# Per-head mean of squares done as one fp32 matmul, with its hand-offs and block order rearranged on TensorE, ScalarE and GpSimd

A Trainium2 kernel in raw Bass, reviewed for correctness before it was run.

## The reference

~~~python
import numpy as np
import jax
import jax.numpy as jnp
def _softmax(x, axis=-1):
    return jax.nn.softmax(x, axis=axis)
def _gelu(x):
    return jax.nn.gelu(x, approximate=True)
def _silu(x):
    return jax.nn.silu(x)
def _sigmoid(x):
    return jax.nn.sigmoid(x)
def _layernorm(x, axis=-1, eps=1e-05):
    m = jnp.mean(x, axis=axis, keepdims=True)
    v = jnp.var(x, axis=axis, keepdims=True)
    return (x - m) / jnp.sqrt(v + eps)
def _scatter_add(tgt, idx, src, axis=0):
    return tgt.at[idx].add(src)
def _segment_sum(src, seg, n):
    return jax.ops.segment_sum(src, seg, n)
kernel_name = 'mk_prb_d1_jaxref_r8_6e9a6e'
def setup_inputs(seed: int=0):
    np.random.seed(seed)
    _w = jnp.asarray
    def _L0_attn_setup():
        import jax, jax.numpy as jnp
        import numpy as np
        H = 16
        CHUNK = 64
        EPS = 1e-05
        def _forward(x, wq, wk, wv, wo, fq1_w, fq1_b, fq2_w, fq2_b, fk1_w, fk1_b, fk2_w, fk2_b, norm_w):
            B, L, D = x.shape
            dk = D // H
            def proj(w):
                return (x @ w.T).reshape(B, L, H, dk).transpose(0, 2, 1, 3)
            q, k, v = (proj(wq), proj(wk), proj(wv))
            q = (q @ fq1_w.T + fq1_b) * (q @ fq2_w.T + fq2_b)
            k = (k @ fk1_w.T + fk1_b) * (k @ fk2_w.T + fk2_b)
            scale = dk ** (-0.5)
            n = L // CHUNK
            qc = q.reshape(B, H, n, CHUNK, dk) * scale
            kc = k.reshape(B, H, n, CHUNK, dk)
            vc = v.reshape(B, H, n, CHUNK, dk)
            kv = jnp.einsum('bhncd,bhnce->bhnde', kc, vc)
            kv = jnp.cumsum(kv, axis=2)
            kv = jnp.concatenate([jnp.zeros_like(kv[:, :, :1]), kv[:, :, :-1]], axis=2)
            inter = jnp.einsum('bhncd,bhnde->bhnce', qc, kv)
            s = jnp.einsum('bhncd,bhnmd->bhncm', qc, kc)
            mask = jnp.tril(jnp.ones((CHUNK, CHUNK), bool))
            s = jnp.where(mask, s, 0.0)
            intra = jnp.einsum('bhncm,bhnmd->bhncd', s, vc)
            o = (inter + intra).reshape(B, H, L, dk)
            o = o * jax.lax.rsqrt(jnp.mean(o * o, axis=-1, keepdims=True) + EPS) * norm_w
            o = o.transpose(0, 2, 1, 3).reshape(B, L, D)
            return o @ wo.T
        key = jax.random.key(seed)
        ks = jax.random.split(key, 16)
        B, L, D = (2, 512, 256)
        dk = D // H
        g = 2 ** (-2.5)
        def xav(k, n):
            lim = g * np.sqrt(6.0 / (2 * n))
            return jax.random.uniform(k, (n, n), jnp.float32, -lim, lim)
        return {'x': jax.random.normal(ks[0], (B, L, D), jnp.float32), 'wq': xav(ks[1], D), 'wk': xav(ks[2], D), 'wv': xav(ks[3], D), 'wo': xav(ks[4], D), 'fq1_w': xav(ks[5], dk), 'fq1_b': jnp.zeros((dk,), jnp.float32), 'fq2_w': xav(ks[6], dk), 'fq2_b': jnp.zeros((dk,), jnp.float32), 'fk1_w': xav(ks[7], dk), 'fk1_b': jnp.zeros((dk,), jnp.float32), 'fk2_w': xav(ks[8], dk), 'fk2_b': jnp.zeros((dk,), jnp.float32), 'norm_w': jnp.ones((dk,), jnp.float32)}
    _L0_attn_in = _L0_attn_setup()
    def _L0_ffn_setup():
        import jax, jax.numpy as jnp
        import numpy as np
        TOP_P = 0.9
        S, B, H, I, E = (256, 4, 256, 512, 8)
        def _top_p_weights(probs, top_p):
            order = jnp.argsort(-probs, axis=-1)
            sp = jnp.take_along_axis(probs, order, axis=-1)
            cum = jnp.cumsum(sp, axis=-1)
            exceed = cum > top_p
            first_idx = jnp.argmax(exceed, axis=-1)
            first = jnp.arange(probs.shape[-1])[None, :] == first_idx[:, None]
            keep = ~exceed | first
            kept = jnp.where(keep, sp, 0.0)
            t_idx = jnp.arange(probs.shape[0])[:, None]
            return jnp.zeros_like(probs).at[t_idx, order].set(kept)
        key = jax.random.key(seed)
        ks = jax.random.split(key, 5)
        scale = 0.02
        return {'hidden_states': jax.random.normal(ks[0], (S, B, H), dtype=jnp.float32), 'router_w': jax.random.normal(ks[1], (E, H), dtype=jnp.float32) * scale, 'gate_w': jax.random.normal(ks[2], (E, I, H), dtype=jnp.float32) * scale, 'up_w': jax.random.normal(ks[3], (E, I, H), dtype=jnp.float32) * scale, 'down_w': jax.random.normal(ks[4], (E, H, I), dtype=jnp.float32) * scale}
    _L0_ffn_in = _L0_ffn_setup()
    _d = {'L0_attn_x': _L0_attn_in['x'], 'L0_attn_wq': _L0_attn_in['wq'], 'L0_attn_wk': _L0_attn_in['wk'], 'L0_attn_wv': _L0_attn_in['wv'], 'L0_attn_wo': _L0_attn_in['wo'], 'L0_attn_fq1_w': _L0_attn_in['fq1_w'], 'L0_attn_fq1_b': _L0_attn_in['fq1_b'], 'L0_attn_fq2_w': _L0_attn_in['fq2_w'], 'L0_attn_fq2_b': _L0_attn_in['fq2_b'], 'L0_attn_fk1_w': _L0_attn_in['fk1_w'], 'L0_attn_fk1_b': _L0_attn_in['fk1_b'], 'L0_attn_fk2_w': _L0_attn_in['fk2_w'], 'L0_attn_fk2_b': _L0_attn_in['fk2_b'], 'L0_attn_norm_w': _L0_attn_in['norm_w'], 'L0_ffn_router_w': _L0_ffn_in['router_w'], 'L0_ffn_gate_w': _L0_ffn_in['gate_w'], 'L0_ffn_up_w': _L0_ffn_in['up_w'], 'L0_ffn_down_w': _L0_ffn_in['down_w']}
    _x0 = _d['L0_attn_x']
    _d['L0_attn_x'] = jax.random.normal(jax.random.fold_in(jax.random.key(seed), 1), (16, 256, 256), dtype=_x0.dtype)
    del _x0
    return _d
def reference(L0_attn_x, L0_attn_wq, L0_attn_wk, L0_attn_wv, L0_attn_wo, L0_attn_fq1_w, L0_attn_fq1_b, L0_attn_fq2_w, L0_attn_fq2_b, L0_attn_fk1_w, L0_attn_fk1_b, L0_attn_fk2_w, L0_attn_fk2_b, L0_attn_norm_w, L0_ffn_router_w, L0_ffn_gate_w, L0_ffn_up_w, L0_ffn_down_w):
    def _L0_attn_ref(x, wq, wk, wv, wo, fq1_w, fq1_b, fq2_w, fq2_b, fk1_w, fk1_b, fk2_w, fk2_b, norm_w):
        import jax, jax.numpy as jnp
        import numpy as np
        H = 16
        CHUNK = 64
        EPS = 1e-05
        def _forward(x, wq, wk, wv, wo, fq1_w, fq1_b, fq2_w, fq2_b, fk1_w, fk1_b, fk2_w, fk2_b, norm_w):
            B, L, D = x.shape
            dk = D // H
            def proj(w):
                return (x @ w.T).reshape(B, L, H, dk).transpose(0, 2, 1, 3)
            q, k, v = (proj(wq), proj(wk), proj(wv))
            q = (q @ fq1_w.T + fq1_b) * (q @ fq2_w.T + fq2_b)
            k = (k @ fk1_w.T + fk1_b) * (k @ fk2_w.T + fk2_b)
            scale = dk ** (-0.5)
            n = L // CHUNK
            qc = q.reshape(B, H, n, CHUNK, dk) * scale
            kc = k.reshape(B, H, n, CHUNK, dk)
            vc = v.reshape(B, H, n, CHUNK, dk)
            kv = jnp.einsum('bhncd,bhnce->bhnde', kc, vc)
            kv = jnp.cumsum(kv, axis=2)
            kv = jnp.concatenate([jnp.zeros_like(kv[:, :, :1]), kv[:, :, :-1]], axis=2)
            inter = jnp.einsum('bhncd,bhnde->bhnce', qc, kv)
            s = jnp.einsum('bhncd,bhnmd->bhncm', qc, kc)
            mask = jnp.tril(jnp.ones((CHUNK, CHUNK), bool))
            s = jnp.where(mask, s, 0.0)
            intra = jnp.einsum('bhncm,bhnmd->bhncd', s, vc)
            o = (inter + intra).reshape(B, H, L, dk)
            o = o * jax.lax.rsqrt(jnp.mean(o * o, axis=-1, keepdims=True) + EPS) * norm_w
            o = o.transpose(0, 2, 1, 3).reshape(B, L, D)
            return o @ wo.T
        return _forward(x, wq, wk, wv, wo, fq1_w, fq1_b, fq2_w, fq2_b, fk1_w, fk1_b, fk2_w, fk2_b, norm_w)
    def _L0_ffn_ref(hidden_states, router_w, gate_w, up_w, down_w):
        import jax, jax.numpy as jnp
        import numpy as np
        TOP_P = 0.9
        S, B, H, I, E = (256, 4, 256, 512, 8)
        def _top_p_weights(probs, top_p):
            order = jnp.argsort(-probs, axis=-1)
            sp = jnp.take_along_axis(probs, order, axis=-1)
            cum = jnp.cumsum(sp, axis=-1)
            exceed = cum > top_p
            first_idx = jnp.argmax(exceed, axis=-1)
            first = jnp.arange(probs.shape[-1])[None, :] == first_idx[:, None]
            keep = ~exceed | first
            kept = jnp.where(keep, sp, 0.0)
            t_idx = jnp.arange(probs.shape[0])[:, None]
            return jnp.zeros_like(probs).at[t_idx, order].set(kept)
        s, b, h = hidden_states.shape
        x = hidden_states.reshape(-1, h)
        probs = jax.nn.softmax(x @ router_w.T, axis=-1)
        w = _top_p_weights(probs, TOP_P)
        out = jnp.zeros_like(x)
        n_exp = router_w.shape[0]
        for e in range(n_exp):
            g = jax.nn.silu(x @ gate_w[e].T)
            u = x @ up_w[e].T
            y = g * u @ down_w[e].T
            out = out + y * w[:, e:e + 1]
        return out.reshape(s, b, h)
    x = L0_attn_x
    xn = _layernorm(x, axis=-1)
    x = x + _L0_attn_ref(xn, L0_attn_wq, L0_attn_wk, L0_attn_wv, L0_attn_wo, L0_attn_fq1_w, L0_attn_fq1_b, L0_attn_fq2_w, L0_attn_fq2_b, L0_attn_fk1_w, L0_attn_fk1_b, L0_attn_fk2_w, L0_attn_fk2_b, L0_attn_norm_w) + _L0_ffn_ref(xn, L0_ffn_router_w, L0_ffn_gate_w, L0_ffn_up_w, L0_ffn_down_w)
    return x
_drawn_inputs = setup_inputs
def setup_inputs(seed=0):
    import zlib
    import numpy as np
    out = dict(_drawn_inputs(seed))
    spreads = {'L0_attn_fq1_b': (0.0, 0.8),
     'L0_attn_fq2_b': (0.0, 0.78),
     'L0_attn_fk1_b': (0.0, 0.698),
     'L0_attn_fk2_b': (0.0, 0.8),
     'L0_attn_norm_w': (1.0, 0.6)}
    factors = {'L0_attn_wq': 8.0,
     'L0_attn_wk': 7.375,
     'L0_attn_wv': 5.176,
     'L0_attn_wo': 5.184,
     'L0_attn_fq1_w': 7.765,
     'L0_attn_fq2_w': 8.0,
     'L0_attn_fk1_w': 8.0,
     'L0_attn_fk2_w': 7.218,
     'L0_ffn_router_w': 8.0,
     'L0_ffn_gate_w': 6.546,
     'L0_ffn_up_w': 6.46,
     'L0_ffn_down_w': 6.469}
    for name, (base, spread) in spreads.items():
        noise = np.random.default_rng([zlib.crc32(name.encode()), seed]).standard_normal(out[name].shape)
        drawn = base * np.exp(spread * noise) if base else spread * noise
        out[name] = jnp.asarray(drawn.astype(out[name].dtype))
    for name, factor in factors.items():
        out[name] = (out[name] * factor).astype(out[name].dtype)
    return out
~~~

## The kernel before

This version passed the check below.

Parts that the change does not touch are left out, as marked.

~~~python
from contextlib import ExitStack
import concourse.bass as bass
from concourse import mybir
from concourse.alu_op_type import AluOpType as ALU
F32 = mybir.dt.float32
F32R = mybir.dt.float32r
BF16 = mybir.dt.bfloat16
I32 = mybir.dt.int32
U32 = mybir.dt.uint32
ACT = mybir.ActivationFunctionType
X_AXIS = mybir.AxisListType.X
P = 128
NT = 4096
D = 256
KC = D // P
BLK = 512
NBLK = NT // BLK
TT = BLK // P
DK = 16
HH = P // DK
PAIRS = HH // 2
NE = 8
NI = 512
IC = NI // P
TOP_P = 0.9
LN_EPS = 1e-5
RMS_EPS = 1e-5
AUG = D + NE
FT = 256
SUB = FT // P
MAX_TILES = NT // FT
WE = KC * NI * 2 + IC * D
PIECES = 4
PW = WE // PIECES
NGROUP = 2 * 2 * PAIRS
NS = 2
LAG = 2
DMA = 16
# ... lines 39 to 61 left out
def build(nc, x, wqk_nat, small, wvr, wo, wffn, out):
    ctx = ExitStack()
    with ctx:
        def sb(name, shape, dt=F32):
            return ctx.enter_context(nc.sbuf_tensor(name, shape, dt))
        def ps(name, shape, dt=F32):
            return ctx.enter_context(nc.psum_tensor(name, shape, dt))
        def sem(name):
            return ctx.enter_context(nc.semaphore(name))
        x_blk = x.rearrange("(s t p) d -> s p t d", t=TT, p=P)
        out_blk = out.rearrange("(s t p) d -> s p t d", t=TT, p=P)
        table = nc.dram_tensor("gather_table", [NT, AUG], F32, kind="Internal").ap()
        table_blk = table.rearrange("(s t p) d -> s p t d", t=TT, p=P)
        ident = sb("ident", [P, P])
        head_mask = sb("head_mask", [P, HH, DK])
        head_mean = sb("head_mean", [P, P], F32R)
        causal = sb("causal", [P, P])
        before = sb("before", [P, P], BF16)
        ones_bf = sb("ones_bf", [P, P], BF16)
        lo_iota = sb("lo_iota", [P, P])
        hi_iota = sb("hi_iota", [P, NT // P])
        part = sb("part", [P, 1])
        lower_e = sb("lower_e", [P, NE, NE])
        parity = sb("parity", [P, 2])
        parity_b = sb("parity_b", [P, 2])
        eps = sb("eps", [P, 1])
        bq2 = sb("bq2", [P, 1])
        smalls = sb("smalls", [P, 4 * DK + 5])
        wqk_hi = sb("wqk_hi", [P, 4, KC, D], F32R)
        wqk_lo = sb("wqk_lo", [P, 4, KC, D], F32R)
        wvr_hi = sb("wvr_hi", [P, KC, AUG], F32R)
# ... lines 93 to 106 left out
        def sb1(name, shape, dt=F32):
            return ph1.enter_context(nc.sbuf_tensor(name, shape, dt))
# ... lines 109 to 156 left out
        def sb2(name, shape, dt=F32):
            return ph2.enter_context(nc.sbuf_tensor(name, shape, dt))
# ... lines 159 to 170 left out
        w_tok = sb2("w_tok", [P, (NE * MAX_TILES + 1) * SUB * NE])
        A = [ps(f"A{i}", [P, 512]) for i in range(4)]
        S = [ps(f"S{i}", [P, 512]) for i in range(2)]
        k_banks = [(A[0], A[2]), (A[3], A[0])]
        q_banks = [(A[1], A[3]), (A[2], A[1])]
        values_banks = [A[0], A[1], A[2], A[3]]
        kt_banks = [A[0], A[3]]
        wo_banks = [A[2], A[1]]
        rank_bank = idx_bank = A[0]
        ms_bank = A[1]
        xt_banks = [A[2], A[0]]
        scores_banks = S
        O = [ps(f"O{i}", [P, 512]) for i in range(2)]
        names = ("small_in vo_in natural masks counts feat_ok fused_ps fused_ok split_ok setup_dve setup_act "
                 "x_in xn_ok xt_ps xhi_ok xlo_ok lg_ok proj_ps t2_ok qk_ok v_ps v_ok kf_ok kt_ps kt_ok kv_ps kv_ok "
                 "s_ps s_ok pv_ps sqhi_ok sq_ok ms_ps ro_ok var_ok rs0_ok ln_x_ok ln_o_ok on_ok onhi_ok onlo_ok wo_ps xr_in yout_free y_ok "
                 "ls_ok ex_ok sel_ok rank_ps rank_ok slot_ok lo_ok oh_ok idx_ps idx_ok w_ok table_in "
                 "dve_step pool_step act_step tab_ok w_in wsplit "
                 "gi_step gathered xg_free ghi_ok glo_ok gu_ps silu_ok h_free hhi_ok hlo_ok y_ps ya_ok yd_ok "
                 "wt_ok scattered pool_gate dve_gate pe_gate act_gate whi_ok")
        sems = {n: sem(n) for n in names.split()}
        (small_in, vo_in, natural, masks, counts, feat_ok, fused_ps, fused_ok, split_ok, setup_dve, setup_act,
         x_in, xn_ok, xt_ps, xhi_ok, xlo_ok, lg_ok, proj_ps, t2_ok, qk_ok, v_ps, v_ok, kf_ok, kt_ps, kt_ok, kv_ps, kv_ok,
         s_ps, s_ok, pv_ps, sqhi_ok, sq_ok, ms_ps, ro_ok, var_ok, rs0_ok, ln_x_ok, ln_o_ok, on_ok, onhi_ok, onlo_ok, wo_ps, xr_in, yout_free, y_ok,
         ls_ok, ex_ok, sel_ok, rank_ps, rank_ok, slot_ok, lo_ok, oh_ok, idx_ps, idx_ok, w_ok, table_in,
         dve_step, pool_step, act_step, tab_ok, w_in, wsplit,
         gi_step, gathered, xg_free, ghi_ok, glo_ok, gu_ps, silu_ok, h_free, hhi_ok, hlo_ok, y_ps, ya_ok, yd_ok,
         wt_ok, scattered, pool_gate, dve_gate, pe_gate, act_gate, whi_ok) = [sems[n] for n in names.split()]
        nat = w_raw[:, 0:2 * KC * D].rearrange("p (m c k) -> p m c k", m=2, c=KC)
        wvr_raw = w_raw[:, 2 * KC * D:2 * KC * D + KC * AUG].rearrange("p (c k) -> p c k", c=KC)
        wo_raw = w_raw[:, 2 * KC * D + KC * AUG:3 * KC * D + KC * AUG].rearrange("p (c k) -> p c k", c=KC)
        down0 = 2 * KC * NI
        def bank_gu(ic):
            return (A[1], A[2], A[3], S[0])[ic]
        block = ctx.enter_context(nc.Block())
        @block.sync
        def _(sp):
            sp.dma_start(xa[:, :, :], x_blk[0]).then_inc(x_in, DMA)
            sp.dma_start(smalls[:, :], small).then_inc(small_in, DMA)
            sp.dma_start(nat, wqk_nat).then_inc(natural, DMA)
            sp.dma_start(wvr_raw, wvr).then_inc(vo_in, DMA)
            sp.dma_start(wo_raw, wo).then_inc(vo_in, DMA)
            sp.wait_ge(split_ok, 2)
            sp.dma_start(w_raw[:, :], wffn[0]).then_inc(w_in, DMA)
            sp.wait_ge(xn_ok, 1)
            sp.dma_start(xa[:, :, :], x_blk[1]).then_inc(x_in, DMA)
            def first_half(s, first, more):
                if not first:
                    sp.wait_ge(y_ok, 2 * s)
                    sp.dma_start(xr[:, :, :], x_blk[s - 1]).then_inc(xr_in, DMA)
                sp.wait_ge(w_ok, s + 1)
                sp.dma_start(table_blk[s], xna[:, :, :]).then_inc(table_in, DMA)
                if not first:
                    sp.wait_ge(y_ok, 2 * s + 2)
                    sp.dma_start(out_blk[s - 1], yout[:, :, :]).then_inc(yout_free, DMA)
                if more:
                    sp.wait_ge(xn_ok, s + 2)
                    sp.dma_start(xa[:, :, :], x_blk[s + 2]).then_inc(x_in, DMA)
            def next_weights(e):
                sp.wait_ge(wsplit, PIECES * e)
                sp.dma_start(w_raw[:, :], wffn[e]).then_inc(w_in, DMA)
            first_half(0, True, True)
            with sp.Fori(0, NBLK - 3) as s:
                first_half(s + 1, False, True)
            first_half(NBLK - 2, False, False)
            first_half(NBLK - 1, False, False)
            sp.wait_ge(y_ok, 2 * NBLK)
            sp.dma_start(xr[:, :, :], x_blk[NBLK - 1]).then_inc(xr_in, DMA)
            next_weights(1)
            sp.wait_ge(y_ok, 2 * NBLK + 2)
            sp.dma_start(out_blk[NBLK - 1], yout[:, :, :]).then_inc(yout_free, DMA)
            for e in range(2, NE):
                next_weights(e)
        @block.gpsimd
        def _(pool):
            g = nc.gpsimd
            g.memset(ident[:, :], 0.0).then_inc(pool_step, 1)
            g.memset(head_mask[:, :, :], 1.0).then_inc(pool_step, 1)
            g.memset(causal[:, :], 1.0).then_inc(pool_step, 1)
            g.memset(before[:, :], 1.0).then_inc(pool_step, 1)
            g.memset(lower_e[:, :, :], 1.0).then_inc(pool_step, 1)
            pool.wait_ge(pool_step, 5)
            g.affine_select(out=ident[:, :], in_=ident[:, :], compare_op=ALU.not_equal, fill=1.0,
                            base=0, pattern=[[-1, P]], channel_multiplier=1).then_inc(pool_step, 1)
            g.affine_select(out=head_mask[:, :, :], in_=head_mask[:, :, :], compare_op=ALU.is_ge, fill=0.0,
                            base=0, pattern=[[-DK, HH], [0, DK]], channel_multiplier=1).then_inc(pool_step, 1)
            g.affine_select(out=causal[:, :], in_=causal[:, :], compare_op=ALU.is_ge, fill=0.0,
                            base=0, pattern=[[1, P]], channel_multiplier=-1).then_inc(pool_step, 1)
            g.affine_select(out=before[:, :], in_=before[:, :], compare_op=ALU.is_ge, fill=0.0,
                            base=-1, pattern=[[1, P]], channel_multiplier=-1).then_inc(pool_step, 1)
            g.affine_select(out=lower_e[:, :, :], in_=lower_e[:, :, :], compare_op=ALU.is_ge, fill=0.0,
                            base=-1, pattern=[[1, NE], [-1, NE]], channel_multiplier=0).then_inc(pool_step, 1)
            pool.wait_ge(pool_step, 10)
            g.affine_select(out=head_mask[:, :, :], in_=head_mask[:, :, :], compare_op=ALU.is_ge, fill=0.0,
                            base=DK - 1, pattern=[[DK, HH], [0, DK]], channel_multiplier=-1).then_inc(pool_step, 1)
            pool.wait_ge(pool_step, 11)
            g.tensor_scalar(head_mean[:, :], head_mask[:, :, :].rearrange("p h d -> p (h d)"), 1.0 / DK, None,
                            ALU.mult).then_inc(masks, 1)
# ... lines 269 to 280 left out
            g.memset(vz[:, :, :, :, :], 0.0).then_inc(counts, 1)
            g.memset(yout[:, 0, 0:1], 0.0).then_inc(yout_free, DMA)
            def first_keys(s, half):
                pool.wait_ge(qk_ok, 6 * s + (2, 6)[half])
                first = [kz[:, half, par, :].rearrange("p (b c m) -> p b c m", b=2, c=2)[:, :, 0, :]
                         for par in range(2)]
                g.tensor_tensor(kf[:, half, :, :], first[0], first[1], ALU.add).then_inc(kf_ok, 1)
            def outputs_low(s, half):
                pool.wait_ge(onhi_ok, 2 * s + half + 1)
                g.tensor_tensor(on_lo[:, half, :], on[:, half, :], on_hi[:, half, :].bitcast(F32),
                                ALU.subtract).then_inc(onlo_ok, 1)
            def low_piece(par, c0):
                whi = w_hi[par][:, bass.ds(c0, PW)]
                g.tensor_tensor(w_lo[par][:, bass.ds(c0, PW)], w_raw[:, bass.ds(c0, PW)], whi.bitcast(F32),
                                ALU.subtract).then_inc(wsplit, 1)
            def add_rows():
                for sub in range(SUB):
                    pool.indirect_dma_start(
                        out=out, out_offset=bass.IndirectOffsetOnAxis(ap=s_idx[:, sub:sub + 1], axis=0),
                        in_=ybuf[:, sub, :], in_offset=None, compute_op=ALU.add).then_inc(scattered, DMA)
            def add_zeros(n):
                if n == 0:
                    pool.wait_ge(xn_ok, NBLK)
                    pool.wait_ge(yout_free, 2 * DMA)
                    g.iota(s_idx[:, :], pattern=[[P, SUB]], base=0, channel_multiplier=1).then_inc(pool_step, 1)
                    g.memset(ybuf[:, :, :], 0.0).then_inc(pool_step, 1)
                    pool.wait_ge(pool_step, 13)
                else:
                    pool.wait_ge(scattered, n * (SUB * DMA))
                add_rows()
            def squares_low(s, half):
                pool.wait_ge(sqhi_ok, 2 * s + half + 1)
                g.tensor_tensor(on_lo[:, half, :], sq[:, half, :], on_hi[:, half, :].bitcast(F32),
                                ALU.subtract).then_inc(sq_ok, 1)
            def first_half(s, first, last):
                if not first:
                    squares_low(s - 1, 1)
                    outputs_low(s - 1, 0)
                    outputs_low(s - 1, 1)
                first_keys(s, 1)
                if last:
                    for piece in range(PIECES):
                        pool.wait_ge(whi_ok, piece + 1)
                        low_piece(0, piece * PW)
                    add_zeros(0)
            def second_half(s, last):
                squares_low(s, 0)
                if not last:
                    first_keys(s + 1, 0)
            first_keys(0, 0)
            first_half(0, True, False)
            with pool.Fori(0, NBLK - 2) as s:
                second_half(s, False)
                first_half(s + 1, False, False)
            second_half(NBLK - 2, False)
            first_half(NBLK - 1, False, True)
            second_half(NBLK - 1, True)
            add_zeros(1)
            squares_low(NBLK - 1, 1)
            outputs_low(NBLK - 1, 0)
            outputs_low(NBLK - 1, 1)
            add_zeros(2)
            step = pool.alloc_register("pool_steps")
            pool.reg_mov(step, 13)
            def link(ins):
                ins.then_inc(pool_step, 1)
                pool.wait_ge(pool_step, pool.snap(step) + 1)
                pool.reg_add(step, step, 1)
                pool.sem_inc(pool_gate, 1)
            pool.wait_ge(tab_ok, 1)
            pool.wait_ge(table_in, DMA * NBLK)
            done = pool.alloc_register("tiles_done")
            col1 = pool.alloc_register("col1")
            col2 = pool.alloc_register("col2")
            pieces = pool.alloc_register("pieces")
# ... lines 356 to 358 left out
            def gather(col):
                n = pool.snap(done)
                pool.wait_ge(xg_free, n + 1)
                pool.wait_ge(wt_ok, n + 1)
                pool.sem_inc(pool_gate, 1)
                link(g.tensor_copy(g_idx[:, :], idx_all[:, bass.ds(col, SUB)]))
                for sub in range(SUB):
                    pool.indirect_dma_start(
                        out=xg[:, sub, :], out_offset=None, in_=table,
                        in_offset=bass.IndirectOffsetOnAxis(ap=g_idx[:, sub:sub + 1], axis=0)).then_inc(gathered, DMA)
            def scatter():
                pool.wait_ge(yout_free, DMA * (NBLK + 1))
                n = pool.snap(done)
                pool.wait_ge(ya_ok, n + 1)
                pool.wait_ge(yd_ok, n + 1)
                pool.wait_ge(scattered, (n + 1) * (SUB * DMA))
                pool.sem_inc(pool_gate, 1)
# ... lines 376 to 421 left out
        def _(act):
            a = nc.scalar
            a.preload_act_table_set("natural_log_exp_and_others")
            def token_rstd(s):
                act.wait_ge(var_ok, s + 1)
                a.activation(ln_x[:, :], var_eps[:, :], ACT.Ln).then_inc(ln_x_ok, 1)
                act.wait_ge(ln_x_ok, s + 1)
                a.activation(rstd_x[:, :], ln_x[:, :], ACT.Exp, scale=-0.5).then_inc(rs0_ok, 1)
            def head_rstd(s, half):
                act.wait_ge(ms_ps, 2 * s + half + 1)
                a.activation(ln_o[:, half, :], ms_bank[:, :], ACT.Ln, bias=eps[:, 0:1]).then_inc(ln_o_ok, 1)
                act.wait_ge(ln_o_ok, 2 * s + half + 1)
                a.activation(rstd_o[:, half, :], ln_o[:, half, :], ACT.Exp, scale=-0.5).then_inc(ro_ok, 1)
            def heads_hi(s, half):
                act.wait_ge(on_ok, 2 * s + half + 1)
                a.activation(on_hi[:, half, :], on[:, half, :], ACT.Copy).then_inc(onhi_ok, 1)
            def front(s, banks=xt_banks):
                for c in range(KC):
                    act.wait_ge(xt_ps, KC * s + c + 1)
                    a.activation(xT_hi[:, c, :], banks[c][:, :], ACT.Copy).then_inc(xhi_ok, 1)
            def one_hot_tokens(s):
                act.wait_ge(slot_ok, s + 1)
                a.activation(oh_rhs[:, :, 0, :], oh_hi[:, :, :], ACT.Copy, scale=part[:, 0:1])
                for t in range(TT):
                    e = slice(t * NE, (t + 1) * NE)
                    last = a.activation(oh_rhs[:, e, 1, :], oh_hi[:, e, :], ACT.Copy, scale=tile_no[:, t:t + 1])
                last.then_inc(oh_ok, 1)
            def keys2(s, half):
                act.wait_ge(proj_ps, 4 * s + (1, 4)[half])
                for par in range(2):
                    a.activation(t2k[:, half, par, :], k_banks[half][1][:, :], ACT.Identity, bias=parity_b[:, par:par + 1],
                                 scale=parity[:, par:par + 1]).then_inc(t2_ok, 1)
            def queries2(s, half):
                act.wait_ge(proj_ps, 4 * s + half + 2)
                a.activation(t2q[:, half, :], q_banks[half][1][:, :], ACT.Identity, bias=bq2[:, 0:1],
                             scale=DK ** -0.5).then_inc(t2_ok, 1)
            def high_piece(par, c0):
                a.activation(w_hi[par][:, bass.ds(c0, PW)], w_raw[:, bass.ds(c0, PW)], ACT.Copy).then_inc(whi_ok, 1)
            def values_out(s, t):
                act.wait_ge(v_ps, TT * s + (1, 4, 2, 3)[t])
                a.activation(vz[:, t, :, 0:4:3, :], values_banks[t][:, 0:D].rearrange("p (g e d) -> p g e d", e=2, d=DK),
                             ACT.Copy).then_inc(v_ok, 1)
            def keys_by_token(s, half):
                act.wait_ge(kt_ps, 2 * s + half + 1)
                a.activation(k_tok[:, half, :, :].rearrange("p b m -> p (b m)"), kt_banks[half][:, 0:2 * P],
                             ACT.Copy).then_inc(kt_ok, 1)
            def squares(s, half, first=False):
                act.wait_ge(pv_ps, NGROUP * s + NGROUP // 2 * (half + 1))
                a.activation(sq[:, half, :], O[half][:, :], ACT.Square).then_inc(act_step, 1)
                if half == 0 and not first:
                    act.wait_ge(wo_ps, 2 * s)
                act.wait_ge(act_step, 2 * s + half + 1)
                a.activation(on_hi[:, half, :], sq[:, half, :], ACT.Copy).then_inc(sqhi_ok, 1)
            def first_half(s, first, last):
                if not first:
                    squares(s - 1, 1)
                values_out(s, 0)
                values_out(s, 2)
                if not first:
                    head_rstd(s - 1, 1)
                    heads_hi(s - 1, 1)
                values_out(s, 3)
                values_out(s, 1)
                keys_by_token(s, 0)
                act.wait_ge(ls_ok, s + 1)
                a.activation(ex[:, :, :], ls[:, :, :], ACT.Exp).then_inc(ex_ok, 1)
                if not last:
                    token_rstd(s + 1)
                if not first:
                    one_hot_tokens(s - 1)
                queries2(s, 1)
                keys2(s, 1)
                if last:
                    act.wait_ge(w_in, DMA)
                    for piece in range(PIECES):
                        high_piece(0, piece * PW)
                keys_by_token(s, 1)
                squares(s, 0, first)
            def second_half(s, last):
                if not last:
                    front(s + 1)
                head_rstd(s, 0)
                if not last:
                    keys2(s + 1, 0)
                    queries2(s + 1, 0)
                heads_hi(s, 0)
            token_rstd(0)
            for f in range(4):
                if f == 2:
                    front(0, S)
                act.wait_ge(fused_ps, f + 1)
                a.activation(wqk_hi[:, f, :, :].rearrange("p c n -> p (c n)"), A[f][:, :], ACT.Copy).then_inc(setup_act, 1)
            act.wait_ge(setup_dve, 1)
            act.wait_ge(counts, 1)
# ... lines 516 to 533 left out
            def tokens_hi(n):
                act.wait_ge(xg_free, n + 2)
                a.activation(gT_hi[:, :, :].rearrange("p c t -> p (c t)"), A[0][:, :], ACT.Copy).then_inc(ghi_ok, 1)
            tokens_hi(0)
            tiles = TileCounts(act, n_tiles)
            with act.Fori(0, NE // 2) as ep:
                for par in range(2):
# ... lines 541 to 547 left out
                    def next_weights():
                        act.wait_ge(yd_ok, act.snap(done) + 2)
                        act.wait_ge(w_in, (ep * 2 + (par + 2)) * DMA)
                        act.sem_inc(act_gate, 1)
                    with act.Fori(0, n) as j:
# ... lines 553 to 558 left out
                        for ic in range(IC):
                            act.wait_ge(gu_ps, t * IC + (ic + 1))
                            a.activation(sg[:, ic, :], bank_gu(ic)[:, 0:FT], ACT.Silu).then_inc(silu_ok, 1)
                            act.wait_ge(h_free, t * IC + (ic + 1 + IC))
                            a.activation(h_hi[:, ic, :], h[:, ic, :], ACT.Copy).then_inc(hhi_ok, 1)
                        tokens_hi(t + 1)
                        act.wait_ge(y_ps, t * SUB + 1)
                        act.wait_ge(scattered, (t + 3) * (SUB * DMA))
                        a.activation(ybuf[:, 0, :], O[0][:, 0:D], ACT.Copy,
                                     scale=w_tok[:, bass.ds(t * (SUB * NE) + (ep * 2 + par), 1)]).then_inc(ya_ok, 1)
                        act.reg_add(done, done, 1)
                    with act.If(n < PIECES):
# ... lines 571 to 578 left out
        def _(dve):
# ... lines 580 to 844 left out
            with dve.Fori(0, NE // 2) as ep:
                for par in range(2):
                    n = tiles.now()
                    tiles.load_next(ep * 2 + (par + 1))
                    with dve.Fori(0, n):
                        t = dve.snap(done, min_val=0, max_val=NE * MAX_TILES - 1)
                        for ic in range(IC):
                            dve.wait_ge(silu_ok, t * IC + (ic + 1))
                            v.tensor_tensor(h[:, ic, :], sg[:, ic, :], bank_gu(ic)[:, FT:2 * FT], ALU.mult).then_inc(h_free, 1)
                            dve.wait_ge(hhi_ok, t * IC + (ic + 1))
                            v.tensor_tensor(h_lo[:, ic, :], h[:, ic, :], h_hi[:, ic, :].bitcast(F32),
                                            ALU.subtract).then_inc(hlo_ok, 1)
                        tokens_lo(t + 1)
                        dve.wait_ge(y_ps, t * SUB + 2)
                        dve.wait_ge(scattered, (t + 3) * (SUB * DMA))
                        v.tensor_scalar(ybuf[:, 1, :], O[1][:, 0:D],
                                        w_tok[:, bass.ds(t * (SUB * NE) + (NE + par) + ep * 2, 1)], None,
                                        ALU.mult).then_inc(yd_ok, 1)
                        dve.reg_add(done, done, 1)
                    tiles.step()
        @block.tensor
        def _(pe):
# ... lines 867 to 876 left out
            def project(bank, f, half):
# ... lines 878 to 880 left out
                return last
            def values_logits(s, t):
                tok = slice(t * P, (t + 1) * P)
                for c in range(KC):
                    o = product(values_banks[t][:, 0:AUG], xT_hi[:, c, tok], xT_lo[:, c, tok],
                                wvr_hi[:, c, :], wvr_lo[:, c, :], KC, c)
                o.then_inc(v_ps, 1)
            def scores(s, i):
                half, chunk, g = group(i)
# ... lines 890 to 892 left out
                for n in range(4):
                    t, par = n // 2 * 2 + chunk, n % 2
                    tok = slice(t * P, (t + 1) * P)
                    last = mm(scores_banks[i % NS][:, n * P:(n + 1) * P], kz[rows, half, par, tok], q[rows, half, tok],
                              start=True, stop=True, tile_position=(32 * g, 0))
                last.then_inc(s_ps, 1)
            def values(s, i, first=False):
                half, chunk, g = group(i)
                if i % (NGROUP // 2) == 0 and not first:
                    pe.wait_ge(on_ok, 2 * s - 1 + half)
                if i == 0:
                    pe.wait_ge(v_ok, TT * s + 2)
                if i == PAIRS:
                    pe.wait_ge(v_ok, TT * s + TT)
                if chunk == 1 and g == 0:
                    pe.wait_ge(kv_ok, 2 * s + half + 1)
                    for b in range(2):
                        second = slice((2 * b + 1) * P, (2 * b + 2) * P)
                        mm(O[half][:, second], kv[:, half, b, :], q[:, half, second], start=False, stop=True,
                           skip_group_check=True)
                pe.wait_ge(s_ok, NGROUP * s + i + 1)
                for n in range(4):
                    t, par = n // 2 * 2 + chunk, n % 2
                    w = vz[:, t, half * PAIRS + g, 2 * par:2 * par + 2, :].rearrange("p a d -> p (a d)")
                    last = mm(O[half][32 * g:32 * g + 32, t * P:(t + 1) * P], w, s_sb[:, i % NS, n, :],
                              start=(chunk == 0 and n == 0), stop=True, skip_group_check=True, tile_position=(0, 32 * g))
                last.then_inc(pv_ps, 1)
            def mean_squares(s, half):
                pe.wait_ge(sq_ok, 2 * s + half + 1)
                mm(ms_bank[:, :], head_mean[:, :], on_hi[:, half, :], start=True, stop=False)
                mm(ms_bank[:, :], head_mean[:, :], on_lo[:, half, :], start=False, stop=True).then_inc(ms_ps, 1)
            def slot_tokens(s):
                pe.wait_ge(oh_ok, s + 1)
                pe.wait_ge(lo_ok, s + 1)
                for e in range(NE):
                    for t in range(TT):
                        n = t * NE + e
                        o = mm(idx_bank[:, e * 64:(e + 1) * 64], oh_lo[:, n, :],
                               oh_rhs[:, n, :, :].rearrange("p a n -> p (a n)"), start=(t == 0), stop=(t == TT - 1))
                o.then_inc(idx_ps, 1)
            def output_projection(s, i):
                pe.wait_ge(onlo_ok, 2 * s + 2)
                for t in (2 * i, 2 * i + 1):
                    tok = slice(t * P, (t + 1) * P)
                    for half in range(2):
                        o = product(wo_banks[i][:, t % 2 * D:(t % 2 + 1) * D], on_hi[:, half, tok], on_lo[:, half, tok],
                                    wo_hi[:, half, :], wo_lo[:, half, :], 2, half)
                o.then_inc(wo_ps, 1)
            def keys_by_token(s, half):
                pe.wait_ge(kf_ok, 2 * s + half + 1)
# ... lines 943 to 950 left out
                o.then_inc(kv_ps, 1)
            def ranks(s):
                pe.wait_ge(sel_ok, s + 1)
                chosen = sel[:, :, :].rearrange("p t e -> p (t e)")
                mm(rank_bank[:, 0:TT * NE], before[:, :], chosen, start=True, stop=True)
                mm(rank_bank[:, TT * NE:2 * TT * NE], ones_bf[:, :], chosen, start=True, stop=True).then_inc(rank_ps, 1)
            def first_half(s, first):
                pe.wait_ge(qk_ok, 6 * s + 2)
                if first:
                    pe.wait_ge(split_ok, 2)
                values_logits(s, 0)
                values_logits(s, 2)
                pe.wait_ge(qk_ok, 6 * s + 3)
                scores(s, 0)
                scores(s, 1)
                for i in range(NGROUP // 2 + 1):
                    values(s, i, first)
                    scores(s, i + NS)
                    if i == 0:
                        if not first:
                            mean_squares(s - 1, 1)
                        values_logits(s, 3)
                        if not first:
                            pe.wait_ge(ln_o_ok, 2 * s)
                        values_logits(s, 1)
                        pe.wait_ge(lg_ok, 2 * s + 1)
                        keys_by_token(s, 0)
                    if i == 1:
                        project(q_banks[1][0], 0, 1)
                    if i == 2:
                        pe.wait_ge(lg_ok, 2 * s + 2)
                        project(q_banks[1][1], 1, 1).then_inc(proj_ps, 1)
                        state(s, 0)
                    if i == 3:
                        project(k_banks[1][0], 2, 1)
                    if i == 4:
                        project(k_banks[1][1], 3, 1).then_inc(proj_ps, 1)
                    if i == 5 and not first:
                        pe.wait_ge(qk_ok, 6 * s + 4)
                        output_projection(s - 1, 0)
                    if i == 7:
# ... lines 992 to 998 left out
                        if not first:
                            slot_tokens(s - 1)
            def second_half(s, last):
                for i in range(NGROUP // 2 + 1, NGROUP):
                    values(s, i)
                    if i + NS < NGROUP:
                        scores(s, i + NS)
                    if i == 9 and not last:
                        pe.wait_ge(y_ok, 2 * s + 1)
                        transposes(s + 1, 0)
                    if i == 10:
                        if not last:
                            pe.wait_ge(idx_ok, s + 1)
                            transposes(s + 1, 1)
                        pe.wait_ge(y_ok, 2 * s + 2)
                    if i == 11:
                        mean_squares(s, 0)
                    if last:
                        continue
                    if i == 11:
                        pe.wait_ge(xlo_ok, KC * s + 2 * KC)
                        project(k_banks[0][0], 2, 0)
                    if i == 12:
                        project(k_banks[0][1], 3, 0).then_inc(proj_ps, 1)
                    if i == 13:
                        pe.wait_ge(ln_o_ok, 2 * s + 1)
                        project(q_banks[0][0], 0, 0)
                    if i == 14:
                        project(q_banks[0][1], 1, 0).then_inc(proj_ps, 1)
            pe.wait_ge(natural, DMA)
            for f in range(4):
# ... lines 1030 to 1051 left out
            second_half(NBLK - 1, True)
            pe.wait_ge(ln_o_ok, 2 * NBLK - 1)
            mean_squares(NBLK - 1, 1)
            output_projection(NBLK - 1, 0)
            pe.wait_ge(idx_ok, NBLK)
            slot_tokens(NBLK - 1)
            pe.wait_ge(ln_o_ok, 2 * NBLK)
            output_projection(NBLK - 1, 1)
            pe.nop().then_inc(xg_free, 1)
            pe.wait_ge(tab_ok, 1)
            done = pe.alloc_register("pe_tiles")
            pe.reg_mov(done, 0)
            def tokens(n):
                pe.wait_ge(gathered, n * (SUB * DMA) + SUB * DMA)
                for c in range(KC):
                    for sub in range(SUB):
                        last = nc.tensor.transpose(A[0][:, c * FT + sub * P:c * FT + (sub + 1) * P],
                                                   xg[:, sub, c * P:(c + 1) * P], ident[:, :])
                last.then_inc(xg_free, 1)
            tokens(0)
            pe.wait_ge(y_ok, 2 * NBLK + 2)
            tiles = TileCounts(pe, n_tiles)
            with pe.Fori(0, NE // 2) as ep:
                for par in range(2):
                    n = tiles.now()
                    tiles.load_next(ep * 2 + (par + 1))
                    pe.wait_ge(wsplit, ep * (2 * PIECES) + PIECES * (par + 1))
                    pe.sem_inc(pe_gate, 1)
                    with pe.Fori(0, n):
                        t = pe.snap(done)
                        pe.wait_ge(glo_ok, t + 1)
                        for ic in range(IC):
                            pe.wait_ge(h_free, t * IC + (ic + 1))
                            for m in range(2):
                                for c in range(KC):
                                    w = slice(m * KC * NI + c * NI + ic * P, m * KC * NI + c * NI + (ic + 1) * P)
                                    last = product(bank_gu(ic)[:, m * FT:(m + 1) * FT], w_hi[par][:, w], w_lo[par][:, w],
                                                   gT_hi[:, c, :], gT_lo[:, c, :], KC, c)
                            last.then_inc(gu_ps, 1)
                        tokens(t + 1)
                        pe.wait_ge(ya_ok, t + 2)
                        pe.wait_ge(yd_ok, t + 2)
                        for ic in range(IC):
                            pe.wait_ge(hlo_ok, t * IC + (ic + 1))
                            w = slice(down0 + ic * D, down0 + (ic + 1) * D)
                            for sub in range(SUB):
# ... lines 1098 to 1104 left out
def kernel(**inputs):
# ... lines 1106 to 1110 left out
    heads = lambda v: np.tile(v, (HH, 1))
# ... lines 1112 to 1124 left out
    args = {n: nc.dram_tensor(n, v.shape, mybir.dt.from_np(v.dtype), kind="ExternalInput").ap()
            for n, v in arrays.items()}
    out = nc.dram_tensor("out", [NT, D], F32, kind="ExternalOutput").ap()
# ... lines 1128 to 1131 left out
~~~

## The change

The RMS normalisation used to split the squared outputs into a rounded high part and a remainder, staged in `on_hi` and `on_lo`, and summed them with two F32R matmuls. The new version makes `head_mean` fp32 and multiplies it with `sq` directly, so ScalarE signals `sq_ok` itself and GpSimd's `squares_low` and two semaphores go away, along with an unused one. TensorE then issues `mean_squares` earlier in both half-blocks and produces value tiles in the order 0, 2, 1, 3. GpSimd computes the low part of half 0 as soon as its high part exists.

~~~diff
--- before.py
+++ after.py
@@ -73,9 +73,9 @@
         table = nc.dram_tensor("gather_table", [NT, AUG], F32, kind="Internal").ap()
         table_blk = table.rearrange("(s t p) d -> s p t d", t=TT, p=P)
         ident = sb("ident", [P, P])
         head_mask = sb("head_mask", [P, HH, DK])
-        head_mean = sb("head_mean", [P, P], F32R)
+        head_mean = sb("head_mean", [P, P])
         causal = sb("causal", [P, P])
         before = sb("before", [P, P], BF16)
         ones_bf = sb("ones_bf", [P, P], BF16)
         lo_iota = sb("lo_iota", [P, P])
@@ -182,20 +182,20 @@
         scores_banks = S
         O = [ps(f"O{i}", [P, 512]) for i in range(2)]
         names = ("small_in vo_in natural masks counts feat_ok fused_ps fused_ok split_ok setup_dve setup_act "
                  "x_in xn_ok xt_ps xhi_ok xlo_ok lg_ok proj_ps t2_ok qk_ok v_ps v_ok kf_ok kt_ps kt_ok kv_ps kv_ok "
-                 "s_ps s_ok pv_ps sqhi_ok sq_ok ms_ps ro_ok var_ok rs0_ok ln_x_ok ln_o_ok on_ok onhi_ok onlo_ok wo_ps xr_in yout_free y_ok "
+                 "s_ps s_ok pv_ps sq_ok ms_ps ro_ok var_ok rs0_ok ln_x_ok ln_o_ok on_ok onhi_ok onlo_ok wo_ps xr_in yout_free y_ok "
                  "ls_ok ex_ok sel_ok rank_ps rank_ok slot_ok lo_ok oh_ok idx_ps idx_ok w_ok table_in "
-                 "dve_step pool_step act_step tab_ok w_in wsplit "
-                 "gi_step gathered xg_free ghi_ok glo_ok gu_ps silu_ok h_free hhi_ok hlo_ok y_ps ya_ok yd_ok "
+                 "dve_step pool_step tab_ok w_in wsplit "
+                 "gathered xg_free ghi_ok glo_ok gu_ps silu_ok h_free hhi_ok hlo_ok y_ps ya_ok yd_ok "
                  "wt_ok scattered pool_gate dve_gate pe_gate act_gate whi_ok")
         sems = {n: sem(n) for n in names.split()}
         (small_in, vo_in, natural, masks, counts, feat_ok, fused_ps, fused_ok, split_ok, setup_dve, setup_act,
          x_in, xn_ok, xt_ps, xhi_ok, xlo_ok, lg_ok, proj_ps, t2_ok, qk_ok, v_ps, v_ok, kf_ok, kt_ps, kt_ok, kv_ps, kv_ok,
-         s_ps, s_ok, pv_ps, sqhi_ok, sq_ok, ms_ps, ro_ok, var_ok, rs0_ok, ln_x_ok, ln_o_ok, on_ok, onhi_ok, onlo_ok, wo_ps, xr_in, yout_free, y_ok,
+         s_ps, s_ok, pv_ps, sq_ok, ms_ps, ro_ok, var_ok, rs0_ok, ln_x_ok, ln_o_ok, on_ok, onhi_ok, onlo_ok, wo_ps, xr_in, yout_free, y_ok,
          ls_ok, ex_ok, sel_ok, rank_ps, rank_ok, slot_ok, lo_ok, oh_ok, idx_ps, idx_ok, w_ok, table_in,
-         dve_step, pool_step, act_step, tab_ok, w_in, wsplit,
-         gi_step, gathered, xg_free, ghi_ok, glo_ok, gu_ps, silu_ok, h_free, hhi_ok, hlo_ok, y_ps, ya_ok, yd_ok,
+         dve_step, pool_step, tab_ok, w_in, wsplit,
+         gathered, xg_free, ghi_ok, glo_ok, gu_ps, silu_ok, h_free, hhi_ok, hlo_ok, y_ps, ya_ok, yd_ok,
          wt_ok, scattered, pool_gate, dve_gate, pe_gate, act_gate, whi_ok) = [sems[n] for n in names.split()]
         nat = w_raw[:, 0:2 * KC * D].rearrange("p (m c k) -> p m c k", m=2, c=KC)
         wvr_raw = w_raw[:, 2 * KC * D:2 * KC * D + KC * AUG].rearrange("p (c k) -> p c k", c=KC)
         wo_raw = w_raw[:, 2 * KC * D + KC * AUG:3 * KC * D + KC * AUG].rearrange("p (c k) -> p c k", c=KC)
@@ -307,27 +307,21 @@
                     pool.wait_ge(pool_step, 13)
                 else:
                     pool.wait_ge(scattered, n * (SUB * DMA))
                 add_rows()
-            def squares_low(s, half):
-                pool.wait_ge(sqhi_ok, 2 * s + half + 1)
-                g.tensor_tensor(on_lo[:, half, :], sq[:, half, :], on_hi[:, half, :].bitcast(F32),
-                                ALU.subtract).then_inc(sq_ok, 1)
             def first_half(s, first, last):
                 if not first:
-                    squares_low(s - 1, 1)
-                    outputs_low(s - 1, 0)
                     outputs_low(s - 1, 1)
                 first_keys(s, 1)
                 if last:
                     for piece in range(PIECES):
                         pool.wait_ge(whi_ok, piece + 1)
                         low_piece(0, piece * PW)
                     add_zeros(0)
             def second_half(s, last):
-                squares_low(s, 0)
                 if not last:
                     first_keys(s + 1, 0)
+                outputs_low(s, 0)
             first_keys(0, 0)
             first_half(0, True, False)
             with pool.Fori(0, NBLK - 2) as s:
                 second_half(s, False)
@@ -335,10 +329,8 @@
             second_half(NBLK - 2, False)
             first_half(NBLK - 1, False, True)
             second_half(NBLK - 1, True)
             add_zeros(1)
-            squares_low(NBLK - 1, 1)
-            outputs_low(NBLK - 1, 0)
             outputs_low(NBLK - 1, 1)
             add_zeros(2)
             step = pool.alloc_register("pool_steps")
             pool.reg_mov(step, 13)
@@ -457,32 +449,28 @@
                              scale=DK ** -0.5).then_inc(t2_ok, 1)
             def high_piece(par, c0):
                 a.activation(w_hi[par][:, bass.ds(c0, PW)], w_raw[:, bass.ds(c0, PW)], ACT.Copy).then_inc(whi_ok, 1)
             def values_out(s, t):
-                act.wait_ge(v_ps, TT * s + (1, 4, 2, 3)[t])
+                act.wait_ge(v_ps, TT * s + (1, 3, 2, 4)[t])
                 a.activation(vz[:, t, :, 0:4:3, :], values_banks[t][:, 0:D].rearrange("p (g e d) -> p g e d", e=2, d=DK),
                              ACT.Copy).then_inc(v_ok, 1)
             def keys_by_token(s, half):
                 act.wait_ge(kt_ps, 2 * s + half + 1)
                 a.activation(k_tok[:, half, :, :].rearrange("p b m -> p (b m)"), kt_banks[half][:, 0:2 * P],
                              ACT.Copy).then_inc(kt_ok, 1)
-            def squares(s, half, first=False):
+            def squares(s, half):
                 act.wait_ge(pv_ps, NGROUP * s + NGROUP // 2 * (half + 1))
-                a.activation(sq[:, half, :], O[half][:, :], ACT.Square).then_inc(act_step, 1)
-                if half == 0 and not first:
-                    act.wait_ge(wo_ps, 2 * s)
-                act.wait_ge(act_step, 2 * s + half + 1)
-                a.activation(on_hi[:, half, :], sq[:, half, :], ACT.Copy).then_inc(sqhi_ok, 1)
+                a.activation(sq[:, half, :], O[half][:, :], ACT.Square).then_inc(sq_ok, 1)
             def first_half(s, first, last):
                 if not first:
                     squares(s - 1, 1)
                 values_out(s, 0)
                 values_out(s, 2)
                 if not first:
                     head_rstd(s - 1, 1)
                     heads_hi(s - 1, 1)
+                values_out(s, 1)
                 values_out(s, 3)
-                values_out(s, 1)
                 keys_by_token(s, 0)
                 act.wait_ge(ls_ok, s + 1)
                 a.activation(ex[:, :, :], ls[:, :, :], ACT.Exp).then_inc(ex_ok, 1)
                 if not last:
@@ -495,9 +483,9 @@
                     act.wait_ge(w_in, DMA)
                     for piece in range(PIECES):
                         high_piece(0, piece * PW)
                 keys_by_token(s, 1)
-                squares(s, 0, first)
+                squares(s, 0)
             def second_half(s, last):
                 if not last:
                     front(s + 1)
                 head_rstd(s, 0)
@@ -918,10 +906,9 @@
                               start=(chunk == 0 and n == 0), stop=True, skip_group_check=True, tile_position=(0, 32 * g))
                 last.then_inc(pv_ps, 1)
             def mean_squares(s, half):
                 pe.wait_ge(sq_ok, 2 * s + half + 1)
-                mm(ms_bank[:, :], head_mean[:, :], on_hi[:, half, :], start=True, stop=False)
-                mm(ms_bank[:, :], head_mean[:, :], on_lo[:, half, :], start=False, stop=True).then_inc(ms_ps, 1)
+                mm(ms_bank[:, :], head_mean[:, :], sq[:, half, :], start=True, stop=True).then_inc(ms_ps, 1)
             def slot_tokens(s):
                 pe.wait_ge(oh_ok, s + 1)
                 pe.wait_ge(lo_ok, s + 1)
                 for e in range(NE):
@@ -962,18 +949,18 @@
                 values_logits(s, 2)
                 pe.wait_ge(qk_ok, 6 * s + 3)
                 scores(s, 0)
                 scores(s, 1)
+                if not first:
+                    mean_squares(s - 1, 1)
                 for i in range(NGROUP // 2 + 1):
                     values(s, i, first)
                     scores(s, i + NS)
                     if i == 0:
                         if not first:
-                            mean_squares(s - 1, 1)
-                        values_logits(s, 3)
-                        if not first:
                             pe.wait_ge(ln_o_ok, 2 * s)
                         values_logits(s, 1)
+                        values_logits(s, 3)
                         pe.wait_ge(lg_ok, 2 * s + 1)
                         keys_by_token(s, 0)
                     if i == 1:
                         project(q_banks[1][0], 0, 1)
@@ -1010,9 +997,8 @@
                         if not last:
                             pe.wait_ge(idx_ok, s + 1)
                             transposes(s + 1, 1)
                         pe.wait_ge(y_ok, 2 * s + 2)
-                    if i == 11:
                         mean_squares(s, 0)
                     if last:
                         continue
                     if i == 11:
~~~

## The check

The check is the build for the chip, then a run in the instruction-level simulator with its race detector on. The run must end, and the outputs must be finite and agree with the reference within bounds. The ways it can end:

A. it passes
B. a data race: two accesses to the same memory (SBUF, PSUM or DRAM) that nothing orders, a PSUM bank conflict among them
C. a semaphore race: a wait that different increments can meet, or an increment or clear that is not ordered with a wait and can change what the wait sees
D. deadlock or hang: instructions wait on each other for ever, whether the build finds the cycle, the simulator stops, or the run times out
E. NaN or inf turns up in an output or on the way
F. wrong values: finite, but they differ from the reference by more than the check allows
G. a read of memory that was never written or still holds another tile's data, or an access out of bounds
H. the build refuses the kernel: no space, an operand or instruction that the hardware rules do not allow, or a check of the builder such as low-precision accumulation
I. the chip stops the program with an error

## The review, before the run

**Semaphore counts.**
- `sq_ok` now has one producer, `squares(s, half)` on ScalarE, in the order (0,0), (0,1), (1,0) and so on. Its value after (s, half) is 2s+half+1, which is what `pe.wait_ge(sq_ok, 2 * s + half + 1)` asks.
- `onlo_ok` still rises once per half and in the same order. `outputs_low(s, 0)` ends `second_half(s)`, and `outputs_low(s, 1)` opens the next `first_half` or sits in the tail. `output_projection` still waits for 2s+2.
- `v_ps` now follows tiles 0, 2, 1, 3, so `(1, 3, 2, 4)[t]` is right for each tile. The `v_ok` waits of TT·s+2 and TT·s+4 still cover tiles {0,2} and all four.

**`on_hi` after losing `act.wait_ge(wo_ps, 2 * s)`.** That wait protected the staging write of the squares, which no longer exists. The remaining writer, `heads_hi(s, 0)`, follows `head_rstd(s, 0)`, which waits for `ms_ps` 2s+1. TensorE raises that in `second_half(s)`, after `output_projection(s-1, ·)` has read `on_hi`, and matmuls complete in order. Half 1 follows the same chain one step later.

**`on_lo` and `on`.** `outputs_low(s, 0)` waits for `onhi_ok` 2s+1, which lies behind the same `ms_ps` value, so the old reads of `on_lo` are over. DVE's next write of `on` lies behind the next `ms_ps`. TensorE reaches that only after `output_projection(s)` waited for `onlo_ok` 2s+2.

**`sq`.** The next write of a half waits for `pv_ps` of the next block, which TensorE raises after the earlier `mean_squares`. GpSimd no longer reads the buffer.

**Bank A[1].** In the half-blocks it serves `ms_bank`, `q_banks[0][0]`, `q_banks[1][1]`, `values_banks[1]` and `wo_banks[1]`.
- The moved `mean_squares(s - 1, 1)` comes after `pe.wait_ge(qk_ok, 6 * s + 3)`, so the query projection there has been consumed.
- `values_logits(s, 1)` still waits for `ln_o_ok` 2s, when the logarithm has read the bank.
- `mean_squares(s, 0)` at i == 10 sits directly after `pe.wait_ge(y_ok, 2 * s + 2)`, so the output projection has been drained.
- The projection at i == 13 still waits for `ln_o_ok` 2s+1.
- A[3] is free for tile 3 after the same `qk_ok` wait.

**Deadlock.**
- The earlier mean of half 1 needs ScalarE's `squares(s-1, 1)`. That follows `heads_hi(s-1, 0)`, which needs `on_ok` 2s−1, and `values(s, 0)` already needed that value. Its `pv_ps` value comes from matmuls issued earlier.
- The `ln_o_ok` wait now stands before tile 3. ScalarE reaches that logarithm after `values_out` 0 and 2, which need only `v_ps` TT·s+2.
- At i == 10, `squares(s, 0)` needs `pv_ps` 16s+8 and the second `kt_ps`, both earlier in TensorE's order. The transposes that feed `front(s+1)` are issued before this wait.
- In the last block the mean no longer waits behind GpSimd's weight pieces and `add_zeros(0)`.

**GpSimd without `squares_low`.** `first_keys` overwrites `kf` only after a `qk_ok` value that depends on projections issued after the old `kf` was read. GpSimd's `g_idx` and `xg` start behind `tab_ok`, `xg_free` and the last `outputs_low`, which lies behind the final mean.

**Dtypes, shapes, numerics.** The old subtraction used `sq` without a bitcast, so it is fp32 and matches `head_mean`. The output is 512 fp32 columns, one bank, with `start=True, stop=True`. The weight 1/16 is exact, and fp32 loses nothing against the split. `squares` dropped only a defaulted argument, so two-argument calls still bind.

**Least trusted place.** DVE's reading of the router logits from `values_banks` is not shown. If it waited tile by tile in the old order 3 then 1, the swap would let it read A[3] one count early. The shown consumers point to pairs: `lg_ok` rises twice per block, A[0] and A[2] are reused after the first, A[1] and A[3] after the second. Waits at counts 2 and 4 do not notice a swap inside the second pair. A leftover use of a removed semaphore name is the other unseen risk.

Chances: A 86, B 6, C 1, D 2, E 0.5, F 1.5, G 0.5, H 2, I 0.5.

Forecast: A.

## The result

The version passed the check.

## Which parts matter

Each of these was run through the same check:

- the change without its part at lines 194 to 318 (from `s_ps, s_ok, pv_ps, sqhi_ok, sq_ok, ms_ps, ro_ok, var_ok, rs0_ok, ln_x_`) of the kernel before: was refused by the build ("ValueError: not enough values to unpack (expected 83, got 80) /   line 1120, in kernel: build(nc, out=out, **args) /   line 192, in build: (small_in, vo_in, natural, masks, counts, feat_ok, fused_ps, fused_ok, split_ok, setup_dve, setup_act,")

## Why

**What decides it.** The whole change passed the simulator with its race detector on. The one run with a part left out stopped at the build with "expected 83, got 80". `names` had lost three semaphores while the unpacked tuple still listed them. That version never reached the simulator, so it shows only that the two lists must change together. The ordering below comes from the printed lines, with the meaning of `qk_ok`, `y_ok` and `on_ok`, whose producers are left out, read from their names and counts.

**Bank A[1].** In the half-blocks it holds two query projections, the means, value tile 1 and an output projection at different times.
- `mean_squares(s - 1, 1)` moved up, but it still follows `pe.wait_ge(qk_ok, 6 * s + 3)`, so the query projection has been consumed.
- `values_logits(s, 1)` still follows `pe.wait_ge(ln_o_ok, 2 * s)`, which `head_rstd(s - 1, 1)` raises after ScalarE has read the mean. Had tile 1 been put ahead of that wait, TensorE could have written a bank ScalarE was still reading (not run).
- `mean_squares(s, 0)` moved to i == 10, directly after `pe.wait_ge(y_ok, 2 * s + 2)`.

**Value tiles.** TensorE now raises `v_ps` for tiles 0, 2, 1, 3, and `(1, 3, 2, 4)[t]` gives tile 1 count 4s+3 and tile 3 count 4s+4. With the new map but the old TensorE order, tile 3 would have met tile 1's wait and ScalarE could have read A[1] early (not run). The old map with the new order would only have made ScalarE wait longer, since it reads 1 before 3.

**`on_hi` without the `wo_ps` wait.** That wait protected a staging write that is gone. The remaining write, `heads_hi(s, 0)`, stands after `head_rstd(s, 0)`, which waits for `ms_ps` 2s+1. TensorE raises it in `second_half(s)`, after the output projection of block s-1 has read `on_hi`.

**`on_lo`, `on` and `sq`.** `outputs_low(s, 0)` waits for `onhi_ok` 2s+1, behind the same `ms_ps` value. The write of `on` lies in lines left out; it should come after the next mean, whose result the normalised output uses. TensorE issues that mean after the projection that waited for `onlo_ok` 2s+2. `squares` rewrites `sq` after a `pv_ps` count that TensorE raises later than the matmul that read it.

**No cycle.** On TensorE, `values(s - 1, 15)`, the last value group of block s-1, precedes the moved mean of half 1. On ScalarE, `heads_hi(s - 1, 0)` precedes `squares(s - 1, 1)`. So the mean waits for `squares`, which waits for `on_ok` 2s-1 and `pv_ps` 16s. TensorE already needed that `on_ok` value at `values(s, 0)`, and that `pv_ps` value comes from matmuls already issued. At i == 10 the transposes that feed `front(s + 1)` are issued before the mean waits.

**Numbers.** The weight 1/16 is exact. One fp32 matmul replaces a split into two parts, and the outputs stayed within bounds.

**Not settled.** ScalarE's read of A[3] for tile 3 is now last of the four. The printed `v_ok` TT·s+TT wait stands at i == 4, after `project(k_banks[1][0], 2, 1)` writes A[3] at i == 3. The order presumably comes through `lg_ok` 2s+2, whose producer lies in lines left out, or through waits inside `state`, also left out. The pass says only that it holds. No run measured whether the change saves time.

## On a chip

The simulator does not settle the last bits of the chip's fp32 matmul against its own, nor the time gained; nothing shown covers either. The Trainium skill's PSUM page says two engines in one bank and quadrant at once raise an error on the chip. The A[1] hand-offs traced above stand behind semaphore waits in the printed code, though the producers of `qk_ok` and `y_ok` are left out, while the one for tile 3 in A[3] rests on lines left out.

## The review in hindsight

The forecast was right. The deciding step was listing the tenants of A[1] and finding that each moved matmul still stood behind the wait that frees the bank: `qk_ok` 6s+3, `ln_o_ok` 2s and `y_ok` 2s+2. The step on `on_hi` was as important, since it replaced the dropped `wo_ps` wait by the chain through `ms_ps`.

There is one real gap. The line "A[3] is free for tile 3 after the same `qk_ok` wait" covers the write into the bank but not its release. The swap puts `values_out(s, 3)` last, and TensorE projects into A[3] at i == 3, before its printed `v_ok` wait at i == 4. Of the bank reads, the doubtful-place paragraph named only DVE's reads of the logits. ScalarE's read deserved the same remark, though its closing wait lies in lines left out.

## What to carry to other kernels

When a wait is deleted because the write it protected is gone, find the next remaining write to that buffer and show which other semaphore orders it. When work moves within an engine's stream, list every tenant of its PSUM bank and check that the freeing wait still stands before the new position. When producers are reordered, recompute each consumer's count, and check both the filling and the release of each bank whose reader now comes later. Semaphore names and the tuple that unpacks them must change together; the build refused a version where they did not.
